# A change to a kernel

A Trainium2 kernel in Tile for eight cores. Each change is traced through the code before it is run; then its result is given, and at the end why.

## The inputs

From the reference program:

~~~python
kernel_name = 'mk_macaron_d1_jaxref_r8_60d043'
_drawn_inputs = setup_float32
def setup_float32(seed: int=0):
    np.random.seed(seed)
    _w = jnp.asarray
    def _L0_attn_setup():
        import jax, jax.numpy as jnp
        import numpy as np
        B, N, DIM = (2, 256, 256)
        HEADS, DIM_HEAD, GQA = (16, 64, 4)
        KV_HEADS = HEADS // GQA
        DIM_INNER = HEADS * DIM_HEAD
        KV_INNER = KV_HEADS * DIM_HEAD
        THETA = 10000.0
        def _rotate_half(t):
            t1, t2 = jnp.split(t, 2, axis=-1)
            return jnp.concatenate([-t2, t1], axis=-1)
        key = jax.random.key(0)
        k1, k2, k3 = jax.random.split(key, 3)
        x = jax.random.normal(k1, (B, N, DIM), dtype=jnp.float32)
        gamma = jnp.ones((DIM,), dtype=jnp.float32)
        w_qkv = jax.random.normal(k2, (DIM, DIM_INNER + 2 * KV_INNER), dtype=jnp.float32) * DIM ** (-0.5)
        w_out = jax.random.normal(k3, (DIM_INNER, DIM), dtype=jnp.float32) * DIM_INNER ** (-0.5)
        return {'x': x, 'gamma': gamma, 'w_qkv': w_qkv, 'w_out': w_out}
    _L0_attn_in = _L0_attn_setup()
    def _L0_ffn_setup():
        import jax, jax.numpy as jnp
        import numpy as np
        DIM_IN = 256
        DIM_HIDDEN = 1024
        key = jax.random.key(0)
        k_x, k_g, k_u, k_d = jax.random.split(key, 4)
        s_in = 1.0 / np.sqrt(DIM_IN)
        s_hid = 1.0 / np.sqrt(DIM_HIDDEN)
        x = jax.random.normal(k_x, (4, 256, DIM_IN), dtype=jnp.float32)
        w_gate = jax.random.uniform(k_g, (DIM_HIDDEN, DIM_IN), jnp.float32, -s_in, s_in)
        w_up = jax.random.uniform(k_u, (DIM_HIDDEN, DIM_IN), jnp.float32, -s_in, s_in)
        w_down = jax.random.uniform(k_d, (DIM_IN, DIM_HIDDEN), jnp.float32, -s_hid, s_hid)
        return {'x': x, 'w_gate': w_gate, 'w_up': w_up, 'w_down': w_down}
    _L0_ffn_in = _L0_ffn_setup()
    _d = {'L0_attn_x': _L0_attn_in['x'], 'L0_attn_gamma': _L0_attn_in['gamma'], 'L0_attn_w_qkv': _L0_attn_in['w_qkv'], 'L0_attn_w_out': _L0_attn_in['w_out'], 'L0_ffn_w_gate': _L0_ffn_in['w_gate'], 'L0_ffn_w_up': _L0_ffn_in['w_up'], 'L0_ffn_w_down': _L0_ffn_in['w_down']}
    _x0 = _d['L0_attn_x']
    _d['L0_attn_x'] = jax.random.normal(jax.random.fold_in(jax.random.key(0), 1), (8, 256, 256), dtype=_x0.dtype)
    del _x0
    return _d
def setup_float32(seed=0):
    import zlib
    import numpy as np
    out = dict(_drawn_inputs(seed))
    spreads = {'L0_attn_gamma': (1.0, 0.2)}
    factors = {}
    for name, (base, spread) in spreads.items():
        noise = np.random.default_rng([zlib.crc32(name.encode()), seed]).standard_normal(out[name].shape)
        drawn = base * np.exp(spread * noise) if base else spread * noise
        out[name] = jnp.asarray(drawn.astype(out[name].dtype))
    for name, factor in factors.items():
        out[name] = (out[name] * factor).astype(out[name].dtype)
    return out
def setup_inputs():
    return {k: jnp.asarray(v).astype(jnp.bfloat16) for k, v in setup_float32(0).items()}
~~~

## The kernel

This version passes the check below.

~~~python
import itertools
import ml_dtypes
import numpy as np
from concourse import mybir
from concourse.libnrt import (
    PhysicalAddress,
    get_dma_mask_from_physical,
    logical_to_physical_core_id,
)
from concourse.masks import make_identity
BF = mybir.dt.bfloat16
F32 = mybir.dt.float32
ALU = mybir.AluOpType
ACT = mybir.ActivationFunctionType
ORDER = (
    "warm.PE.0 fill.PE bn10.V fill.PE fill.PE fill.PE bn11.V Tu.PE.1 fill.PE ag10.V fill.PE "
    "ag11.V fill.PE ve10.V fill.PE eTu.V fill.PE pw10.P Twg0a.PE.2 ve11.V bu.P Twg0b.PE pw11.P "
    "xn10.V T10.PE.3 ewg0.V Td.PE.4 eT10.A Twg1a.PE.5 eTd.A Twg1b.PE xn11.V gf00.PE.6 bd.P "
    "ewg1.V T11.PE.7 uf00.PE.1 sgf00.A gf01.PE.3 eT11.A hf00.V uf01.PE.2 sgf01.A gf10.PE.4 "
    "hf01.V dn10a.PE.0 sgf10.A uf10.PE.5 dn10b.PE wrk.P hf10.V gf11.PE.6 bn20.V uf11.PE.7 "
    "sgf11.A ag20.V xg20.V pw20.P dn11a.PE.1 tbE.A hf11.V rh20.P T20.PE.3 rf20.P rb20.PE.2 "
    "eT20.V dn11b.PE cs0.V x10.A q00.PE.4 bn21.V k0.PE.5 ag21.V eq00.A xg21.V pw21.P q01.PE.6 "
    "ek0.A qc00.V rh21.P T21.PE.7 qs00.P rb21.PE.3 x11.A v0.PE.2 eT21.V eq01.A t20.V q10.PE.0 "
    "t10.V ev0.A qs01.P cs1.V q11.PE.4 eq10.A ks0.V k1.PE.5 kc0.V eq11.A qc01.V rf21.P v1.PE.1 "
    "qc10.V qs10.P ek1.A S000.PE.76 qc11.V ev1.A qs11.V S010.PE.23 t11.V x000.A t21.V S100.PE.04 "
    "x020.A m00.P kc1.V S110.PE.51 ks1.V x010.A m02.V av00.PE.7 x030.A S101.PE.26 m01.P rc00.V "
    "x130.A on00.V av02.PE.3 m03.V x120.A ot00.PE.7 av01.PE.1 rc02.V eo00.V x101.A on02.V "
    "av03.PE.5 pj00.PE.7 x111.A rc03.V rc01.V m10.P S111.PE.32 on03.V x100.A on01.V m11.P "
    "ot03.PE.6 x110.A ot01.PE.5 av10.PE.1 eo03.V x121.A eo01.V ot02.PE.0 av11.PE.4 rc10.V eo02.V "
    "pj01.PE x131.A on10.V m12.P pj02.PE rc11.V tbS.A ot10.PE.6 on11.V pj03.PE m13.P av12.PE.5 "
    "eo10.V bn30.V ot11.PE.3 av13.PE.0 rc12.V ag30.V pj10.PE.1 on12.V x20.A eo11.A ve30.V rc13.V "
    "ot12.PE.2 xm30.V pw30.P pj11.PE on13.V eo12.A T30.PE.4 flag1.V rb30.PE.6 ot13.PE.7 et30.A "
    "pj12.PE eo13.V flagm.PE.5 eT30.V pj13.PE flag2.V gs00.PE.3 bn31.V gs01.PE.2 ag31.V x21.A "
    "ve31.V sgs00.A pw31.P xm31.V us00.PE.0 sgs01.A us01.PE.4 hs00.V T31.PE.7 rb31.PE.6 hs01.V "
    "et31.A dn30a.PE.5 eT31.V dn30b.PE yo0.V "
)
TAIL = (
    "gs10.PE.1 us10.PE.3 sgs10.A gs11.PE.2 hs10.V ubs11.PE.0 sgs11.A uas11.PE.7 dn31p.PE.4 "
    "has11.V hbs11.V dn31q.PE dn31r.PE yo1.V "
)
def input_shard_spec():
    eight = ("core_a", "core_b", "hbm")
    return {
        "L0_attn_x": (eight, None, None),
        "L0_ffn_w_up": (eight, None),
        "L0_ffn_w_down": (None, eight),
    }
def _consts():
    inv = 10000.0 ** (-(np.arange(0, 64, 2, dtype=np.float32) / 64))
    fr = inv[np.arange(128) % 32][:, None] * np.arange(256, dtype=np.float32)[None, :]
    mask = (np.arange(128)[:, None] <= np.arange(128)[None, :]).astype(np.float32)
    return np.concatenate([np.cos(fr), np.sin(fr), mask], axis=1).astype(ml_dtypes.bfloat16)
def kernel(tc, ins, outs):
    nc = tc.nc
    x_d = ins["L0_attn_x"]
    out = outs[0]
    cst_d = nc.inline_tensor(_consts(), name="rope_consts")
    S2 = range(2)
    with (
        tc.sbuf_pool(name="w", bufs=1) as wp,
        tc.psum_pool(name="ps", bufs=1) as pp,
    ):
        def sb(shape, name, dt=BF):
            return wp.tile(shape, dt, name=name)
        def sb2(shape, name, dt=BF):
            return [sb(shape, f"{name}{s}", dt) for s in S2]
        banks = []
        turn = itertools.cycle(range(8))
        def bank(shape, name, dt=F32):
            k = banks.pop(0) if banks else next(turn)
            return pp.tile(shape, dt, name=name, tag=f"b{k}", bufs=1)
        xin = sb([128, 2, 256], "xin")
        wg = sb([128, 8, 256], "wg")
        wu = sb([128, 256], "wu")
        wd = sb([128, 2, 128], "wd")
        uT = sb([128, 2, 128], "uT")
        dT = sb([128, 256], "dT")
        wqkv = sb([128, 2, 1536], "wqkv")
        wo = sb([128, 8, 256], "wo")
        cst = sb([128, 640], "cst")
        gam = sb([128, 256], "gam")
        wgT = sb([128, 2, 1024], "wgT")
        wuT = sb([128, 8, 256], "wuT")
        wdT = sb([128, 8, 256], "wdT")
        wrk = sb([128, 2, 4, 64], "wrk")
        ident = sb([128, 128], "ident")
        ident2 = sb([128, 128], "ident2")
        mhalf = sb([128, 1], "mhalf", F32)
        V = sb([128, 2, 4, 65], "V")
        warm = sb([128, 512], "warm")
        trig2 = cst[:, 0:512].rearrange("p (k t) -> p k t", k=2)
        mask = cst[:, 512:640]
        RMAX = (4 * 1e-5 / 2.56e26) ** -0.5
        wg_d = ins["L0_ffn_w_gate"][:, :].rearrange("(t p) d -> p t d", p=128)
        wo_d = ins["L0_attn_w_out"][:, :].rearrange("(i s kv d) c -> s i d kv c", i=2, s=2, kv=4, d=64)
        gam_d = ins["L0_attn_gamma"][:].unsqueeze(0).to_broadcast([128, 256])
        wqkv_d = ins["L0_attn_w_qkv"][:, :].rearrange("(c p) h -> p c h", p=128)
        nc.sync.dma_start(out=xin[:], in_=x_d[0].rearrange("(s p) d -> p s d", p=128))
        nc.scalar.dma_start(out=wu[:], in_=ins["L0_ffn_w_up"][:, :])
        nc.sync.dma_start(out=wg[:, 0:4, :], in_=wg_d[:, 0:4, :])
        nc.sync.dma_start(out=wg[:, 4:8, :], in_=wg_d[:, 4:8, :])
        nc.sync.dma_start(
            out=wd[:], in_=ins["L0_ffn_w_down"][:, :].rearrange("(c p) h -> p c h", p=128)
        )
        nc.sync.dma_start(out=gam[:], in_=gam_d)
        nc.scalar.preload_act_table(ACT.Silu)
        def later_loads(after):
            loads = [
                nc.sync.dma_start(out=wqkv[:, :, 1024:1536], in_=wqkv_d[:, :, 1024:1536]),
                nc.sync.dma_start(out=cst[:], in_=cst_d[:, :]),
                nc.sync.dma_start(out=wqkv[:, :, 0:1024], in_=wqkv_d[:, :, 0:1024]),
            ]
            for s in S2:
                for i in S2:
                    loads.append(nc.sync.dma_start(
                        out=wo[s * 64 : s * 64 + 64, :, :].rearrange("d (kv i) c -> i d kv c", i=2)[i],
                        in_=wo_d[s, i],
                    ))
            for ld in loads:
                tc.add_manual_dep(
                    ld.ins, after.ins.name,
                    mybir.DependencyInfo(mybir.DependencyClass.Sync, mybir.DependencyReason.DATA),
                    reason="behind the broadcasts")
        NEAR, FAR = range(1, 4), range(4, 8)
        gat = [[sb([128, len(g), 256], f"gat{s}{k}") for k, g in enumerate((NEAR, FAR))] for s in S2]
        landing = [wuT[:], wdT[:]] + [g[:] for p in gat for g in p]
        yo = sb2([128, 256], "yo")
        x1 = sb2([128, 256], "x1")
        x2 = sb2([128, 256], "x2", F32)
        xT1 = sb2([128, 2, 128], "xT1")
        xT2 = sb2([128, 2, 128], "xT2")
        xT3 = sb2([128, 2, 128], "xT3")
        xTc = sb2([128, 2, 128], "xTc")
        rw = sb2([128, 1], "rw", F32)
        rh = {f"{n}{s}": sb([128, 1], f"rh{n}{s}") for n in "23" for s in S2}
        csr = sb2([128, 2, 128], "csr")
        h1 = sb2([128, 8, 128], "h1")
        h2 = sb2([128, 8, 128], "h2")
        qb = sb2([128, 8, 128], "qb")
        kb = sb2([128, 4, 128], "kb")
        qc = sb2([128, 8, 128], "qc")
        qs = sb2([128, 8, 128], "qs")
        kc = sb2([128, 2, 128], "kc")
        ks = sb2([128, 2, 128], "ks")
        t1 = sb2([128, 4, 128], "t1")
        t2 = sb2([128, 4, 128], "t2")
        oT = sb2([128, 8, 128], "oT")
        stt = {f"{n}{s}": sb([128, 6], f"st{n}{s}", F32) for n in "123" for s in S2}
        mvt = {f"{n}{s}": sb([128, 2], f"mv{n}{s}", F32) for n in "123" for s in S2}
        vet = {f"{n}{s}": sb([128, 1], f"ve{n}{s}", F32) for n in "123" for s in S2}
        rst = {f"{n}{s}": sb([128, 1], f"rs{n}{s}", F32) for n in "123" for s in S2}
        xnt = {f"{n}{s}": sb([128, 256], f"xn{n}{s}") for n in "123" for s in S2}
        B = {}
        Pt = {}
        on = {}
        rcall = sb([128, 2, 16], "rcall", F32)
        def copy(e, dst, src):
            return (nc.vector.tensor_copy if e == "V" else nc.scalar.copy)(dst, src)
        def mul(o, a, b, e="V"):
            (nc.gpsimd if e == "P" else nc.vector).tensor_tensor(out=o, in0=a, in1=b, op=ALU.mult)
        def trig(t, s, n):
            return csr[s][:, t, :].unsqueeze(1).to_broadcast([128, n, 128])
        STEP = {}
        SPLIT = ("s11",)
        def step(name, fn):
            STEP[name] = fn
        def f_warm(e):
            B["warm"] = w = bank([128, 512], "warmps")
            for _ in range(4):
                nc.tensor.matmul(w[:], lhsT=warm[:, 0:128], rhs=warm[:], start=True, stop=True)
        step("warm", f_warm)
        step("fill", lambda e: nc.tensor.matmul(
            B["warm"][:, 0:128], lhsT=warm[:, 0:128], rhs=warm[:, 0:128], start=True, stop=True))
        def mk_share(k, src, own, every, sem):
            def tr(e):
                B["T" + k] = tp = bank([128, 256], "T" + k, BF)
                for c in S2:
                    nc.tensor.transpose(tp[:, c * 128 : c * 128 + 128], src[c], ident[:])
            def ev(e):
                i = copy(e, own, B["T" + k][:])
                if k == "d":
                    later_loads(i)
            def send(e):
                inc = cc.remote_dma_broadcast_einops(
                    every[:], own, remote_sem=cc.sems[sem], repeat="R p f -> S p R f")
                cc.wait_inc(cc.sems[sem], inc, acquire=[every[:]])
            step("T" + k, tr)
            step("eT" + k, ev)
            step("b" + k, send)
        mk_share("u", [wu[:, 0:128], wu[:, 128:256]], uT[:].rearrange("p c q -> p (c q)"), wuT, 4)
        mk_share("d", [wd[:, 0, :], wd[:, 1, :]], dT[:], wdT, 5)
        def ln_src(n, s):
            return xin[:, s, :] if n == "1" else B[f"y{1 if n == '2' else 2}{s}"][:]
        def mk_ln(n, s):
            i = f"{n}{s}"
            src = lambda: ln_src(n, s)
            st, mv, ve, rs, xn = stt[i], mvt[i], vet[i], rst[i], xnt[i]
            dst = {"1": xT1, "2": xT2, "3": xTc}[n][s]
            step("bn" + i, lambda e: nc.vector.bn_stats(out=st[:], in_=src()))
            step("ag" + i, lambda e: nc.vector.bn_aggr(out=mv[:], in_=st[:]))
            if n != "2":
                step("ve" + i, lambda e: nc.vector.tensor_scalar_add(ve[:], mv[:, 1:2], 1e-5))
            if n == "1":
                step("xn" + i, lambda e: nc.vector.tensor_scalar(
                    out=xn[:], in0=src(), scalar1=mv[:, 0:1], scalar2=rs[:, 0:1],
                    op0=ALU.subtract, op1=ALU.mult))
            if n == "2":
                step("xg" + i, lambda e: nc.vector.scalar_tensor_tensor(
                    out=xn[:], in0=src(), scalar=mv[:, 0:1], in1=gam[:],
                    op0=ALU.subtract, op1=ALU.mult))
                step("rf" + i, lambda e: nc.gpsimd.tensor_scalar_min(rs[:], rw[s][:], RMAX))
                step("rh" + i, lambda e: nc.gpsimd.tensor_scalar_min(rh[i][:], rw[s][:], RMAX))
            if n == "3":
                step("xm" + i, lambda e: nc.vector.tensor_scalar(
                    out=xn[:], in0=x2[s][:], scalar1=mv[:, 0:1], scalar2=None, op0=ALU.subtract))
            pw_out = {"1": lambda: rs, "2": lambda: rw[s], "3": lambda: rh[i]}[n]()
            pw_in = mv[:, 1:2] if n == "2" else ve[:]
            step("pw" + i, lambda e: nc.gpsimd.tensor_tensor(
                out=pw_out[:], in0=pw_in, in1=mhalf[:], op=ALU.pow))
            def tr(e):
                B["T" + i] = tp = bank([128, 2, 128], "T" + i, BF)
                for c in S2:
                    nc.tensor.transpose(tp[:, c, :], xn[:, c * 128 : c * 128 + 128], ident[:])
            def rb(e):
                B["rb" + i] = bank([128, 128], "rb" + i)
                nc.tensor.matmul(
                    B["rb" + i][:], lhsT=rh[i][:, 0:1].to_broadcast([128, 128]), rhs=ident[:],
                    start=True, stop=True)
            step("T" + i, tr)
            step(("et" if n == "3" else "eT") + i, lambda e: copy(e, dst[:], B["T" + i][:]))
            if n != "1":
                step("rb" + i, rb)
            if n == "2":
                step(f"cs{s}", lambda e: nc.vector.tensor_tensor(
                    out=csr[s][:], in0=trig2[:, :, s * 128 : s * 128 + 128],
                    in1=B["rb" + i][:].unsqueeze(1).to_broadcast([128, 2, 128]), op=ALU.mult))
            if n == "3":
                step("eT" + i, lambda e: nc.vector.tensor_tensor(
                    out=xT3[s][:], in0=xTc[s][:], in1=B["rb" + i][:].unsqueeze(1).to_broadcast([128, 2, 128]),
                    op=ALU.mult))
        for n in "123":
            for s in S2:
                mk_ln(n, s)
        def mk_wgu(k, w, wT, half):
            i = f"w{k}{half}"
            def tr(tiles):
                def f(e):
                    if tiles[0] == 0:
                        B[i] = bank([128, 2, 4, 128], i, BF)
                    for c in S2:
                        for t in tiles:
                            nc.tensor.transpose(
                                B[i][:, c, t, :], w[:, half * 4 + t, c * 128 : c * 128 + 128], ident[:])
                return f
            step("T" + i + "a", tr((0, 1)))
            step("T" + i + "b", tr((2, 3)))
            step("e" + i, lambda e: copy(
                e, wT[:, :, half * 512 : half * 512 + 512],
                B[i][:].rearrange("p c t q -> p c (t q)")))
        for half in S2:
            mk_wgu("g", wg, wgT, half)
        w_g = lambda t, c: wgT[:, c, t * 128 : t * 128 + 128]
        w_u = lambda t, c: wuT[:, t, c * 128 : c * 128 + 128]
        def mk_up(nm, s, xT, h, j):
            i = f"{nm}{s}{j}"
            sg = sb([128, 4, 128], "sg" + i)
            def proj(k, w, a0, n):
                def f(e):
                    B[k + i] = p = bank([128, n, 128], k + i)
                    for a in range(n):
                        t = j * 4 + a0 + a
                        for c in S2:
                            nc.tensor.matmul(
                                p[:, a, :], lhsT=w(t, c), rhs=xT[:, c, :],
                                start=(c == 0), stop=(c == 1))
                return f
            def prod(k, a0, n):
                return lambda e: mul(
                    h[:, j * 4 + a0 : j * 4 + a0 + n, :], B[k + i][:], sg[:, a0 : a0 + n, :])
            step("g" + i, proj("g", w_g, 0, 4))
            step("sg" + i, lambda e: nc.scalar.activation(out=sg[:], in_=B["g" + i][:], func=ACT.Silu))
            if i in SPLIT:
                for k, a0 in (("ua", 0), ("ub", 2)):
                    step(k + i, proj(k, w_u, a0, 2))
                    step("h" + k[1] + i, prod(k, a0, 2))
            else:
                step("u" + i, proj("u", w_u, 0, 4))
                step("h" + i, prod("u", 0, 4))
        for s in S2:
            for j in S2:
                mk_up("f", s, xT1[s], h1[s], j)
                mk_up("s", s, xT3[s], h2[s], j)
        def down(y, h, half, first):
            for t in range(half * 4, half * 4 + 4):
                nc.tensor.matmul(y, lhsT=h[:, t, :], rhs=wdT[:, t, :], start=(first and t == 0), stop=(t == 7))
        def mk_down(s):
            def a1(e):
                B[f"y1{s}"] = bank([128, 256], f"y1{s}")
                y = B[f"y1{s}"][:]
                nc.tensor.matmul(y, lhsT=ident2[:], rhs=xin[:, s, :], start=True, stop=False)
                down(y, h1[s], 0, False)
            def a3(e):
                B[f"y3{s}"] = bank([128, 256], f"y3{s}")
                down(B[f"y3{s}"][:], h2[s], 0, True)
            def part(tiles):
                def f(e):
                    if tiles[0] == 0:
                        B["y31"] = bank([128, 256], "y31")
                    for t in tiles:
                        nc.tensor.matmul(
                            B["y31"][:], lhsT=h2[1][:, t, :], rhs=wdT[:, t, :], start=(t == 0), stop=(t == 7))
                return f
            if s == 1:
                for k, tiles in (("p", (0, 1, 2, 3)), ("q", (4, 5)), ("r", (6, 7))):
                    step("dn31" + k, part(tiles))
            step(f"dn1{s}a", a1)
            step(f"dn1{s}b", lambda e: down(B[f"y1{s}"][:], h1[s], 1, False))
            if s == 0:
                step("dn30a", a3)
                step("dn30b", lambda e: down(B["y30"][:], h2[0], 1, True))
            step(f"yo{s}", lambda e: nc.vector.scalar_tensor_tensor(
                out=yo[s][:], in0=B[f"y3{s}"][:], scalar=0.5, in1=x2[s][:], op0=ALU.mult, op1=ALU.add))
            step(f"x1{s}", lambda e: nc.scalar.activation(
                out=x1[s][:], in_=B[f"y1{s}"][:], func=ACT.Copy, scale=0.5))
            step(f"x2{s}", lambda e: nc.scalar.copy(x2[s][:], B[f"y2{s}"][:]))
        def f_wrk(e):
            for c in S2:
                wk = wqkv[:, c, 1024:1280].rearrange("p (v h d) -> p v h d", v=4, h=2)
                wr = wrk[:, c, :, :].rearrange("p v (h d) -> p v h d", h=2)
                nc.gpsimd.tensor_scalar_mul(wr[:, :, 0, :], wk[:, :, 1, :], -1.0)
                nc.gpsimd.tensor_copy(wr[:, :, 1, :], wk[:, :, 0, :])
        step("wrk", f_wrk)
        def mk_qkv(s):
            def k_(e):
                B[f"k{s}"] = kp = bank([128, 4, 128], f"kp{s}")
                for i in range(4):
                    for c in S2:
                        if i < 2:
                            w = wqkv[:, c, 1024 + i * 128 : 1024 + i * 128 + 128]
                        else:
                            w = wrk[:, c, 2 * (i - 2) : 2 * (i - 2) + 2, :]
                        nc.tensor.matmul(
                            kp[:, i, :], lhsT=w, rhs=xT2[s][:, c, :], start=(c == 0), stop=(c == 1))
            def q_(hf):
                def f(e):
                    B[f"q{s}{hf}"] = qp = bank([128, 4, 128], f"qp{s}{hf}")
                    for i in range(4):
                        t = hf * 4 + i
                        for c in S2:
                            nc.tensor.matmul(
                                qp[:, i, :], lhsT=wqkv[:, c, t * 128 : t * 128 + 128],
                                rhs=xT2[s][:, c, :], start=(c == 0), stop=(c == 1))
                return f
            def v_(e):
                B[f"v{s}"] = vp = bank([128, 4, 64], f"vp{s}")
                for c in S2:
                    nc.tensor.matmul(
                        vp[:], lhsT=xT2[s][:, c, :], rhs=wqkv[:, c, 1280:1536],
                        start=(c == 0), stop=(c == 1))
            step(f"k{s}", k_)
            step(f"ek{s}", lambda e: copy(e, kb[s][:], B[f"k{s}"][:]))
            step(f"t1{s}", lambda e: mul(t1[s][:], kb[s][:], trig(0, s, 4)))
            step(f"t2{s}", lambda e: mul(t2[s][:], kb[s][:], trig(1, s, 4)))
            step(f"kc{s}", lambda e: nc.vector.tensor_tensor(
                out=kc[s][:], in0=t1[s][:, 0:2, :], in1=t2[s][:, 2:4, :], op=ALU.add))
            step(f"ks{s}", lambda e: nc.vector.tensor_tensor(
                out=ks[s][:], in0=t2[s][:, 0:2, :], in1=t1[s][:, 2:4, :], op=ALU.subtract))
            step(f"v{s}", v_)
            def ev(e):
                o, i_, sc = V[:, s, :, 0:64], B[f"v{s}"][:], rst[f"2{s}"][:, 0:1]
                if e == "V":
                    nc.vector.tensor_scalar_mul(o, i_, sc)
                else:
                    nc.scalar.activation(out=o, in_=i_, func=ACT.Copy, scale=sc)
            step(f"ev{s}", ev)
            for hf in S2:
                sl = slice(hf * 4, hf * 4 + 4)
                step(f"q{s}{hf}", q_(hf))
                step(f"eq{s}{hf}", lambda e, hf=hf, sl=sl: copy(e, qb[s][:, sl, :], B[f"q{s}{hf}"][:]))
                step(f"qc{s}{hf}", lambda e, sl=sl: mul(qc[s][:, sl, :], qb[s][:, sl, :], trig(0, s, 4), e))
                step(f"qs{s}{hf}", lambda e, sl=sl: mul(qs[s][:, sl, :], qb[s][:, sl, :], trig(1, s, 4), e))
        def STEP_score(s, u, kt, row_max=None):
                i = f"{s}{u}{kt}"
                sp = [bank([128, 4, 128], f"S{i}{r}") for r in S2]
                for n, (kk, qq) in enumerate(((kc, qc), (ks, qs))):
                    for r in S2:
                        rows = slice(r * 64, r * 64 + 64)
                        nc.tensor.matmul(
                            sp[r][:], lhsT=kk[kt][rows, u, :], rhs=qq[s][rows, u::2, :],
                            start=(n == 0), stop=(n == 1 and row_max is None))
                for r in S2:
                    B[f"S{s}{2 * u + r}{kt}"] = sp[r]
                    if row_max is not None:
                        nc.tensor.matmul(
                            sp[r][:], lhsT=ones[0:16, :], rhs=row_max(2 * u + r), start=False, stop=True)
        def mk_score(s, u, kt):
            step(f"S{s}{u}{kt}", lambda e: STEP_score(s, u, kt))
        def mk_exp(s, kv, kt):
            i = f"{s}{kv}{kt}"
            p = Pt[s, kv, kt] = sb([128, 4, 128], "P" + i)
            step("x" + i, lambda e: nc.scalar.activation(
                out=p[:], in_=B["S" + i][:], func=ACT.Exp, scale=0.125))
            def m(e):
                if e == "P":
                    nc.gpsimd.affine_select(
                        out=p[:], in_=p[:], pattern=[[0, 4], [1, 128]], compare_op=ALU.is_ge,
                        fill=0.0, base=0, channel_multiplier=-1)
                else:
                    mul(p[:], p[:], mask.unsqueeze(1).to_broadcast([128, 4, 128]))
            if kt == s:
                step(f"m{s}{kv}", m)
        def mk_av(s, kv):
            i = f"{s}{kv}"
            rc = rcall[:, s, 4 * kv : 4 * kv + 4].unsqueeze(2)
            o = on[s, kv] = sb([128, 4, 64], "on" + i)
            def av(e):
                B["av" + i] = a = bank([128, 4, 65], "av" + i)
                for j in range(4):
                    for kt in range(s + 1):
                        nc.tensor.matmul(
                            a[:, j, :], lhsT=Pt[s, kv, kt][:, j, :], rhs=V[:, kt, kv, :],
                            start=(kt == 0), stop=(kt == s))
            def ot(e):
                B["ot" + i] = tp = bank([128, 2, 128], "ot" + i, BF)
                for j in S2:
                    nc.tensor.transpose(tp[:, j, :], o[:, 2 * j : 2 * j + 2, :], ident[:])
            def pj(e):
                if kv == 0:
                    B[f"y2{s}"] = bank([128, 256], f"y2{s}")
                y = B[f"y2{s}"][:]
                if kv == 0:
                    nc.tensor.matmul(y, lhsT=ident[:], rhs=x1[s][:], start=True, stop=False)
                for t in (2 * kv, 2 * kv + 1):
                    nc.tensor.matmul(y, lhsT=oT[s][:, t, :], rhs=wo[:, t, :], start=False, stop=(t == 7))
            step("av" + i, av)
            step("rc" + i, lambda e: nc.vector.reciprocal(rc, B["av" + i][:, :, 64:65]))
            step("on" + i, lambda e: mul(o[:], B["av" + i][:, :, 0:64], rc.to_broadcast([128, 4, 64])))
            step("ot" + i, ot)
            step("eo" + i, lambda e: copy(e, oT[s][:, 2 * kv : 2 * kv + 2, :], B["ot" + i][:]))
            step("pj" + i, pj)
        for s in S2:
            mk_down(s)
            mk_qkv(s)
            for kt in range(s + 1):
                for u in S2:
                    mk_score(s, u, kt)
                for kv in range(4):
                    mk_exp(s, kv, kt)
            for kv in range(4):
                mk_av(s, kv)
        step("tbE", lambda e: nc.scalar.preload_act_table(ACT.Exp))
        step("tbS", lambda e: nc.scalar.preload_act_table(ACT.Silu))
        ones = sb([128, 128], "ones")
        fl1 = sb([128, 32], "fl1", F32)
        fl2 = sb([128, 32], "fl2")
        good = sb([1, 1], "good", mybir.dt.int32)
        def f_flag1(e):
            r = rcall[:].rearrange("p s h -> p (s h)")
            nc.vector.tensor_scalar(out=fl1[:], in0=r, scalar1=1e-25, scalar2=None, op0=ALU.is_ge)
            nc.vector.scalar_tensor_tensor(
                out=fl2[:], in0=r, scalar=1e25, in1=fl1[:], op0=ALU.is_le, op1=ALU.mult)
        def f_flagm(e):
            B["flag"] = bank([128, 32], "flag")
            nc.tensor.matmul(B["flag"][:], lhsT=ones[:], rhs=fl2[:], start=True, stop=True)
        def f_flag2(e):
            with nc.allow_low_precision("exact small counts"):
                nc.vector.tensor_reduce(out=good[:], in_=B["flag"][0:1, :], axis=mybir.AxisListType.X, op=ALU.add)
        step("flag1", f_flag1)
        step("flagm", f_flagm)
        step("flag2", f_flag2)
        def fallback():
            negm = sb([128, 128], "negm")
            nc.gpsimd.memset(negm[:], 0.0)
            nc.gpsimd.affine_select(
                out=negm[:], in_=negm[:], pattern=[[-1, 128]], compare_op=ALU.is_ge,
                fill=-3.0e38, base=0, channel_multiplier=1)
            mx = sb([128, 2, 2, 16], "mx", F32)
            mneg = sb([128, 2, 16], "mneg")
            mT = sb([16, 2, 128], "mT")
            mdiag = sb([16, 2, 16, 128], "mdiag")
            for s in S2:
                for kv in range(4):
                    u, r = kv // 2, kv % 2
                    rows = slice(r * 64, r * 64 + 64)
                    for kt in range(s + 1):
                        sp = bank([128, 4, 128], f"N{s}{kv}{kt}")
                        for i in range(4):
                            for n, (kk, qq) in enumerate(((kc, qc), (ks, qs))):
                                nc.tensor.matmul(
                                    sp[:, i, :], lhsT=qq[s][rows, 2 * i + u, :], rhs=kk[kt][rows, u, :],
                                    start=(n == 0), stop=(n == 1))
                        src = sp
                        if kt == s:
                            src = sb([128, 4, 128], f"msk{s}{kv}", F32)
                            nc.vector.tensor_tensor(
                                out=src[:], in0=sp[:], in1=negm[:].unsqueeze(1).to_broadcast([128, 4, 128]),
                                op=ALU.add)
                        nc.vector.tensor_reduce(
                            out=mx[:, s, kt, 4 * kv : 4 * kv + 4], in_=src[:],
                            axis=mybir.AxisListType.X, op=ALU.max)
                if s == 1:
                    nc.vector.tensor_tensor(out=mx[:, 1, 0, :], in0=mx[:, 1, 0, :], in1=mx[:, 1, 1, :], op=ALU.max)
                nc.vector.tensor_scalar_mul(mneg[:, s, :], mx[:, s, 0, :], -1.0)
                tp = bank([16, 128], f"mTp{s}", BF)
                nc.tensor.transpose(tp[:], mneg[:, s, :], ident[:])
                nc.vector.tensor_copy(mT[:, s, :], tp[:])
                mul(mdiag[:, s, :, :], mT[:, s, :].unsqueeze(1).to_broadcast([16, 16, 128]),
                    ident[0:16, 0:16].unsqueeze(2).to_broadcast([16, 16, 128]))
            for s in S2:
                for kt in range(s + 1):
                    for u in S2:
                        STEP_score(s, u, kt, lambda kv: mdiag[:, s, 4 * kv : 4 * kv + 4, :])
                        for kv in (2 * u, 2 * u + 1):
                            STEP[f"x{s}{kv}{kt}"]("A")
                            if kt == s:
                                STEP[f"m{s}{kv}"]("P")
                for kv in range(4):
                    for n, e in (("av", "PE"), ("rc", "V"), ("on", "V"), ("ot", "PE"), ("eo", "V"), ("pj", "PE")):
                        STEP[f"{n}{s}{kv}"](e)
                for n, e in (("bn3", "V"), ("x2", "A"), ("ag3", "V"), ("ve3", "V"), ("pw3", "P"),
                             ("xm3", "V"), ("T3", "PE"), ("et3", "V"), ("rb3", "PE"), ("eT3", "V")):
                    STEP[f"{n}{s}"](e)
            nc.scalar.preload_act_table(ACT.Silu)
            for j in S2:
                for n, e in (("gs", "PE"), ("us", "PE"), ("sgs", "A"), ("hs", "V")):
                    STEP[f"{n}0{j}"](e)
            STEP["dn30a"]("PE")
            STEP["dn30b"]("PE")
            redo = sb([128, 256], "redo")
            nc.vector.scalar_tensor_tensor(
                out=redo[:], in0=B["y30"][:], scalar=0.5, in1=x2[0][:], op0=ALU.mult, op1=ALU.add)
            nc.gpsimd.tensor_copy(yo[0][:], redo[:])
        def run(order):
            for item in order.split():
                name, e, given = (item + ".").split(".")[:3]
                banks[:] = map(int, given)
                STEP[name](e)
            banks.clear()
        def guarded_tail():
            v = nc.values_load(good[0:1, 0:1], min_val=0, max_val=8192)
            with tc.If(v == 128 * 32) as ok:
                run(TAIL)
            with ok.Else():
                fallback()
                run(TAIL)
        with tc.collective(replica_groups=[list(range(8))], shared_outs=landing, sems=6) as cc:
            with tc.manual_schedule(
                engines={
                    mybir.EngineType.PE,
                    mybir.EngineType.Activation,
                    mybir.EngineType.DVE,
                    mybir.EngineType.Pool,
                }
            ):
                nc.vector.memset(warm[:], 0.0)
                make_identity(nc, ident[:])
                nc.gpsimd.memset(ident2[:], 0.0)
                nc.gpsimd.affine_select(
                    out=ident2[:], in_=ident2[:], compare_op=ALU.not_equal, fill=2.0, base=0,
                    pattern=[[-1, 128]], channel_multiplier=1)
                nc.gpsimd.memset(mhalf[:], -0.5)
                nc.gpsimd.memset(ones[:], 1.0)
                nc.gpsimd.memset(V[:, :, :, 64:65], 1.0)
                run(ORDER)
                guarded_tail()
            for arm in tc.SwitchCoreId([mybir.EngineType.Pool, mybir.EngineType.SP, mybir.EngineType.Activation], n=128):
                rank = arm.logical % 8
                root = arm.logical - rank
                phys = lambda lg: logical_to_physical_core_id(lg, arm.node_id_4, trn_type="TRN2")
                if rank:
                    dst = phys(root)
                    pa = PhysicalAddress.from_phys(dst, node_id=arm.node_id_4)
                    k = rank >= 4
                    for s in S2:
                        cc.remote_dma(
                            gat[s][k][:, rank - (4 if k else 1), :], yo[s][:], remote_sem=cc.sems[2 * s + k],
                            pid=pa.pnc, routing_id=pa.rid,
                            dma_engine_mask=get_dma_mask_from_physical(arm.pa.phys, dst),
                        )
                else:
                    cc.wait_entry_barrier(synchronizes=[g[:] for p in gat for g in p])
                    for s in S2:
                        rows = slice(s * 128, s * 128 + 128)
                        nc.scalar.dma_start(out=out[0, rows, :], in_=yo[s][:])
                        for k, g in enumerate((NEAR, FAR)):
                            inc = sum(
                                bin(get_dma_mask_from_physical(phys(root + r), phys(root))).count("1") for r in g
                            )
                            cc.wait_inc(cc.sems[2 * s + k], inc, acquire=[gat[s][k][:]])
                            nc.sync.dma_start(
                                out=out[g[0] : g[-1] + 1, rows, :].rearrange("b p d -> p b d"), in_=gat[s][k][:]
                            )
~~~

## The check

Each version is built for the chip and then run in the instruction-level simulator with its race detector on. The run must end, and the outputs must be finite and agree with the reference within bounds. A version can fail by a data race, a semaphore race, a deadlock, NaN or inf, wrong values, a read of memory that it has not written, or a refusal by the build. The simulator fills memory that was never written with NaN and refuses most reads of bytes that still belong to an earlier tile. Tile gives a tile its slot at its first write; tiles of one tag take their slots in the order in which the code first writes them, while other ready work may be reordered; a deadlock over slots is found when the kernel is built.

## Change 1, to the kernel above

~~~diff
--- before.py
+++ after.py
@@ -13,29 +13,29 @@
 ALU = mybir.AluOpType
 ACT = mybir.ActivationFunctionType
 ORDER = (
-    "warm.PE.0 fill.PE bn10.V fill.PE fill.PE fill.PE bn11.V Tu.PE.1 fill.PE ag10.V fill.PE "
-    "ag11.V fill.PE ve10.V fill.PE eTu.V fill.PE pw10.P Twg0a.PE.2 ve11.V bu.P Twg0b.PE pw11.P "
-    "xn10.V T10.PE.3 ewg0.V Td.PE.4 eT10.A Twg1a.PE.5 eTd.A Twg1b.PE xn11.V gf00.PE.6 bd.P "
-    "ewg1.V T11.PE.7 uf00.PE.1 sgf00.A gf01.PE.3 eT11.A hf00.V uf01.PE.2 sgf01.A gf10.PE.4 "
-    "hf01.V dn10a.PE.0 sgf10.A uf10.PE.5 dn10b.PE wrk.P hf10.V gf11.PE.6 bn20.V uf11.PE.7 "
-    "sgf11.A ag20.V xg20.V pw20.P dn11a.PE.1 tbE.A hf11.V rh20.P T20.PE.3 rf20.P rb20.PE.2 "
-    "eT20.V dn11b.PE cs0.V x10.A q00.PE.4 bn21.V k0.PE.5 ag21.V eq00.A xg21.V pw21.P q01.PE.6 "
-    "ek0.A qc00.V rh21.P T21.PE.7 qs00.P rb21.PE.3 x11.A v0.PE.2 eT21.V eq01.A t20.V q10.PE.0 "
-    "t10.V ev0.A qs01.P cs1.V q11.PE.4 eq10.A ks0.V k1.PE.5 kc0.V eq11.A qc01.V rf21.P v1.PE.1 "
-    "qc10.V qs10.P ek1.A S000.PE.76 qc11.V ev1.A qs11.V S010.PE.23 t11.V x000.A t21.V S100.PE.04 "
-    "x020.A m00.P kc1.V S110.PE.51 ks1.V x010.A m02.V av00.PE.7 x030.A S101.PE.26 m01.P rc00.V "
-    "x130.A on00.V av02.PE.3 m03.V x120.A ot00.PE.7 av01.PE.1 rc02.V eo00.V x101.A on02.V "
-    "av03.PE.5 pj00.PE.7 x111.A rc03.V rc01.V m10.P S111.PE.32 on03.V x100.A on01.V m11.P "
-    "ot03.PE.6 x110.A ot01.PE.5 av10.PE.1 eo03.V x121.A eo01.V ot02.PE.0 av11.PE.4 rc10.V eo02.V "
-    "pj01.PE x131.A on10.V m12.P pj02.PE rc11.V tbS.A ot10.PE.6 on11.V pj03.PE m13.P av12.PE.5 "
-    "eo10.V bn30.V ot11.PE.3 av13.PE.0 rc12.V ag30.V pj10.PE.1 on12.V x20.A eo11.A ve30.V rc13.V "
-    "ot12.PE.2 xm30.V pw30.P pj11.PE on13.V eo12.A T30.PE.4 flag1.V rb30.PE.6 ot13.PE.7 et30.A "
-    "pj12.PE eo13.V flagm.PE.5 eT30.V pj13.PE flag2.V gs00.PE.3 bn31.V gs01.PE.2 ag31.V x21.A "
-    "ve31.V sgs00.A pw31.P xm31.V us00.PE.0 sgs01.A us01.PE.4 hs00.V T31.PE.7 rb31.PE.6 hs01.V "
-    "et31.A dn30a.PE.5 eT31.V dn30b.PE yo0.V "
+    "warm.PE.0 fill.PE bn10.V ra1.PE.1 ra0.PE.2 bn11.V Tu.PE.3 fill.PE ag10.V fill.PE ag11.V "
+    "ve10.V fill.PE fill.PE ve11.V eTu.V pw10.P Twg0a.PE.4 bu.P Twg0b.PE pw11.P xn10.V T10.PE.5 "
+    "ewg0.V Td.PE.6 eT10.A Twg1a.PE.7 eTd.A Twg1b.PE xn11.V gf00.PE.3 bd.P ewg1.V T11.PE.5 "
+    "uf00.PE.4 sgf00.A gf01.PE.6 eT11.A hf00.V uf01.PE.0 sgf01.A gf10.PE.7 hf01.V dn10a.PE "
+    "sgf10.A uf10.PE.3 dn10b.PE hf10.V wrk.P gf11.PE.5 bn20.V uf11.PE.4 sgf11.A ag20.V xg20.V "
+    "dn11a.PE pw20.P tbE.A hf11.V T20.PE.6 rh20.P rf20.P eT20.V rb20.PE.0 dn11b.PE cs0.V x10.A "
+    "q00.PE.7 bn21.V k0.PE.3 ag21.V eq00.A xg21.V pw21.P v0.PE.5 ek0.A rp0.PE.4 qs00.V T21.PE.6 "
+    "rf21.P q01.PE.0 rh21.P x11.A eT21.V qc00.P t20.V ev0.A q11.PE.2 t10.V eq01.A q10.PE.7 ks0.V "
+    "eq11.A kc0.V qc01.P qs01.V rb21.PE.3 k1.PE.6 eq10.A cs1.V S000.PE.15 ek1.A qs11.V qc11.P "
+    "qs10.V S010.PE.02 x010.A t21.V v1.PE.3 t11.V x000.A qc10.P m01.V S110.PE.76 x030.A kc1.V "
+    "ks1.V av01.PE.5 x020.A ev1.V S111.PE.12 m03.P rc01.V x130.A on01.V S101.PE.30 m00.P m02.V "
+    "x120.A ot01.PE.5 x131.A av00.PE.6 av03.PE.7 eo01.V x111.A rc00.V m13.V S100.PE.25 x101.A "
+    "rc03.V on00.V m11.P av02.PE.0 on03.V x121.A ot00.PE.6 av13.PE.3 m10.P rc02.V eo00.V x110.A "
+    "ot03.PE.7 on02.V pj01.PE m12.P pj00.PE eo03.A rc13.V ot02.PE.1 on13.V x100.A av11.PE.6 "
+    "eo02.V pj03.PE tbS.A rc11.V pj02.PE on11.V av10.PE.5 bn30.V ot13.PE.0 ot11.PE.7 rc10.V "
+    "rp1.PE.3 ag30.V av12.PE.2 on10.V x20.A ve30.V eo11.A rc12.V ot10.PE.1 xm30.V pw30.P eo13.A "
+    "on12.V pj11.PE eo10.A T30.PE.6 flag1.V rb30.PE.5 ot12.PE.4 pj10.PE et30.V eo12.A flagm.PE.7 "
+    "pj13.PE eT30.V pj12.PE flag2.V gs00.PE.0 bn31.V gs01.PE.2 ag31.V x21.A ve31.V sgs00.A "
+    "us00.PE.1 pw31.P xm31.V sgs01.A us01.PE.6 hs00.V rb31.PE.4 T31.PE.5 hs01.V et31.A "
+    "dn30a.PE.7 eT31.V dn30b.PE yo0.V "
 )
 TAIL = (
-    "gs10.PE.1 us10.PE.3 sgs10.A gs11.PE.2 hs10.V ubs11.PE.0 sgs11.A uas11.PE.7 dn31p.PE.4 "
+    "gs10.PE.3 us10.PE.0 sgs10.A gs11.PE.2 hs10.V uas11.PE.1 sgs11.A ubs11.PE.5 dn31p.PE.6 "
     "has11.V hbs11.V dn31q.PE dn31r.PE yo1.V "
 )
 def input_shard_spec():
@@ -294,11 +294,6 @@
             for t in range(half * 4, half * 4 + 4):
                 nc.tensor.matmul(y, lhsT=h[:, t, :], rhs=wdT[:, t, :], start=(first and t == 0), stop=(t == 7))
         def mk_down(s):
-            def a1(e):
-                B[f"y1{s}"] = bank([128, 256], f"y1{s}")
-                y = B[f"y1{s}"][:]
-                nc.tensor.matmul(y, lhsT=ident2[:], rhs=xin[:, s, :], start=True, stop=False)
-                down(y, h1[s], 0, False)
             def a3(e):
                 B[f"y3{s}"] = bank([128, 256], f"y3{s}")
                 down(B[f"y3{s}"][:], h2[s], 0, True)
@@ -313,7 +308,7 @@
             if s == 1:
                 for k, tiles in (("p", (0, 1, 2, 3)), ("q", (4, 5)), ("r", (6, 7))):
                     step("dn31" + k, part(tiles))
-            step(f"dn1{s}a", a1)
+            step(f"dn1{s}a", lambda e: down(B[f"y1{s}"][:], h1[s], 0, False))
             step(f"dn1{s}b", lambda e: down(B[f"y1{s}"][:], h1[s], 1, False))
             if s == 0:
                 step("dn30a", a3)
@@ -345,7 +340,7 @@
                 def f(e):
                     B[f"q{s}{hf}"] = qp = bank([128, 4, 128], f"qp{s}{hf}")
                     for i in range(4):
-                        t = hf * 4 + i
+                        t = 2 * i + hf
                         for c in S2:
                             nc.tensor.matmul(
                                 qp[:, i, :], lhsT=wqkv[:, c, t * 128 : t * 128 + 128],
@@ -386,7 +381,7 @@
                     for r in S2:
                         rows = slice(r * 64, r * 64 + 64)
                         nc.tensor.matmul(
-                            sp[r][:], lhsT=kk[kt][rows, u, :], rhs=qq[s][rows, u::2, :],
+                            sp[r][:], lhsT=kk[kt][rows, u, :], rhs=qq[s][rows, 4 * u : 4 * u + 4, :],
                             start=(n == 0), stop=(n == 1 and row_max is None))
                 for r in S2:
                     B[f"S{s}{2 * u + r}{kt}"] = sp[r]
@@ -409,6 +404,16 @@
                     mul(p[:], p[:], mask.unsqueeze(1).to_broadcast([128, 4, 128]))
             if kt == s:
                 step(f"m{s}{kv}", m)
+        done = [0, 0]
+        def mk_resid(s):
+            def r1(e):
+                B[f"y1{s}"] = y = bank([128, 256], f"y1{s}")
+                nc.tensor.matmul(y[:], lhsT=ident2[:], rhs=xin[:, s, :], start=True, stop=False)
+            def r2(e):
+                B[f"y2{s}"] = y = bank([128, 256], f"y2{s}")
+                nc.tensor.matmul(y[:], lhsT=ident[:], rhs=x1[s][:], start=True, stop=False)
+            step(f"ra{s}", r1)
+            step(f"rp{s}", r2)
         def mk_av(s, kv):
             i = f"{s}{kv}"
             rc = rcall[:, s, 4 * kv : 4 * kv + 4].unsqueeze(2)
@@ -425,13 +430,11 @@
                 for j in S2:
                     nc.tensor.transpose(tp[:, j, :], o[:, 2 * j : 2 * j + 2, :], ident[:])
             def pj(e):
-                if kv == 0:
-                    B[f"y2{s}"] = bank([128, 256], f"y2{s}")
-                y = B[f"y2{s}"][:]
-                if kv == 0:
-                    nc.tensor.matmul(y, lhsT=ident[:], rhs=x1[s][:], start=True, stop=False)
+                done[s] += 1
                 for t in (2 * kv, 2 * kv + 1):
-                    nc.tensor.matmul(y, lhsT=oT[s][:, t, :], rhs=wo[:, t, :], start=False, stop=(t == 7))
+                    nc.tensor.matmul(
+                        B[f"y2{s}"][:], lhsT=oT[s][:, t, :], rhs=wo[:, t, :],
+                        start=False, stop=(done[s] % 4 == 0 and t % 2 == 1))
             step("av" + i, av)
             step("rc" + i, lambda e: nc.vector.reciprocal(rc, B["av" + i][:, :, 64:65]))
             step("on" + i, lambda e: mul(o[:], B["av" + i][:, :, 0:64], rc.to_broadcast([128, 4, 64])))
@@ -440,6 +443,7 @@
             step("pj" + i, pj)
         for s in S2:
             mk_down(s)
+            mk_resid(s)
             mk_qkv(s)
             for kt in range(s + 1):
                 for u in S2:
@@ -487,7 +491,7 @@
                         for i in range(4):
                             for n, (kk, qq) in enumerate(((kc, qc), (ks, qs))):
                                 nc.tensor.matmul(
-                                    sp[:, i, :], lhsT=qq[s][rows, 2 * i + u, :], rhs=kk[kt][rows, u, :],
+                                    sp[:, i, :], lhsT=qq[s][rows, 4 * u + i, :], rhs=kk[kt][rows, u, :],
                                     start=(n == 0), stop=(n == 1))
                         src = sp
                         if kt == s:
@@ -514,6 +518,7 @@
                             STEP[f"x{s}{kv}{kt}"]("A")
                             if kt == s:
                                 STEP[f"m{s}{kv}"]("P")
+                STEP[f"rp{s}"]("PE")
                 for kv in range(4):
                     for n, e in (("av", "PE"), ("rc", "V"), ("on", "V"), ("ot", "PE"), ("eo", "V"), ("pj", "PE")):
                         STEP[f"{n}{s}{kv}"](e)
~~~

### Trace

1. Hunks in order.
- ORDER and TAIL: new sequence, new bank digits (tags `b0` to `b7`, bufs=1), new items `ra0`, `ra1`, `rp0`, `rp1`.
- `mk_down`: `a1` goes; `dn1{s}a` now only accumulates into `B["y1s"]`.
- `q_`: `t = 2 * i + hf`, so the slots of `qb/qc/qs` are permuted.
- `STEP_score`: `rhs=qq[s][rows, 4 * u : 4 * u + 4, :]`.
- `mk_resid`: `ra` allocates y1 and opens it with `ident2`; `rp` allocates y2 and opens it with `ident` and `x1`.
- `pj`: no allocation; stop comes from the counter `done[s]`.
- `fallback`: lhsT index `4 * u + i`; `STEP[f"rp{s}"]("PE")` is added before the kv loop.

2. Head mapping. Old slot h held weight tile h, and a score took u::2: u=0 gave 0,2,4,6 and u=1 gave 1,3,5,7. New hf=0 loads t=0,2,4,6 into slots 0..3; hf=1 loads 1,3,5,7 into slots 4..7. The slice 4u:4u+4 gives the same four tiles in the same order. In the fallback, the old `2 * i + u` names tile 2i+u, which now sits in slot 4u+i. The mapping closes, and `oT`/`wo` are untouched.

3. Early banks. warm has bank 0, `ra1` 1, `ra0` 2, Tu 3, Twg0 4, T10 5, Td 6, Twg1 7. gf00 takes 3 after eTu; T11 takes 5 after eT10; uf00 takes 4 after ewg0; gf01 takes 6 after eTd. uf01 takes 0 after the last fill. gf10 takes 7 after ewg1, uf10 takes 3 after sgf00, gf11 5 after eT11, uf11 4 after hf00. T20 takes 6 after sgf01, rb20 0 after hf01. y10 and y11 keep banks 2 and 1, and nothing claims those until later.

4. Does opening y1 early lose a partial sum? `ra1` issues start=True in bank 1, `ra0` in bank 2. The Trainium skill's PSUM page says a first_mm clears bits over the whole bank for the quadrants written, so another group in the same bank would do harm. No other tile is in banks 1 or 2 before x11 and x10. `ident2` is written before `run(ORDER)` and `xin` is a tracked DMA. This closes.

5. Middle banks. q00 7 (after sgf10), k0 3 (hf10), v0 5 (sgf11), rp0 4 (hf11), T21 6 (eT20), q01 0 (cs0), q11 2 (x10 done), q10 7 (eq00), rb21 3 (ek0), k1 6 (eT21). S000 takes 1 and 5: x11 and ev0 precede. S010 takes 0 and 2: eq01 and eq11 precede. v1 takes 3 after cs1. S110 takes 7 and 6 after eq10 and ek1. av01 takes 5 after x010. S111 takes 1 and 2 after x000 and x030. S101 takes 3 and 0 after ev1 and x020. ot01 takes 5 after on01. av00 takes 6 after x130, av03 7 after x120. S100 takes 2 and 5 after x131 and eo01.

6. Late banks. av02 0 (x111), ot00 6 (on00), av13 3 (x101), ot03 7 (on03), ot02 1 (x121), av11 6 (eo00), av10 5 (x110), ot13 0 (on02), ot11 7 (eo03), rp1 3 (on13), av12 2 (x100), ot10 1 (eo02). T30 6 (on11), rb30 5 (on10), ot12 4 (bn30 and x20 precede). flagm 7 (eo11), gs00 0 (eo13), gs01 2 (on12), us00 1 (eo10), us01 6 (et30), rb31 4 (eo12), T31 5 (eT30), dn30a 7 (flag2). TAIL: gs10 3 after x21, us10 0, gs11 2, uas11 1, ubs11 5, dn31p 6, each after its last reader. ORDER holds no slot cycle.

7. Data order in ORDER. S110 needs slots 4..7 of qc/qs[1]; qc11 and qs11 precede. S101 and S100 need qc10 and qs10; both precede. S111 needs kc1 and ks1; both precede. av13 has x130, x131 and m13; av10 has x100, x101 and m10. rp0 follows x10 and rp1 follows x11. bn30 follows pj01, pj00, pj03, pj02, so y20 is complete. All twelve exps lie between tbE and tbS.

8. The stop flag. In ORDER `done[s]` goes 1..4, with stop on the fourth `pj` at odd t. In the fallback it goes 5..8, and 8 % 4 == 0 gives stop again. This closes.

9. Fallback banks. `run` ends with `banks.clear()`, so `fallback` allocates by `next(turn)`, cycling through eight. Which banks do `rp`, `av` and `ot` take? With n the turn position at rp0:
- `rp0`: n (y20, first written here)
- kv 0: av n+1, ot n+2
- kv 1: av n+3, ot n+4
- kv 2: av n+5, ot n+6
- kv 3: av n+7, ot n+8, which is n modulo 8.

`rc`, `on`, `eo` and the new `pj` allocate nothing. So ot03 asks for the same tag as y20.

10. Is y20 finished by then? For kv=3 the order is av, rc, on, ot, eo, pj. `pj` still writes `B["y20"]` after ot03, and `bn30` and `x20` read it later still. With `bufs=1`, ot03's first transpose needs y20's slot released. That release needs pj03; pj03 needs `oT[0][:, 6:8, :]` from eo03; eo03 reads ot03. The cycle is ot03 → release of y20 → pj03 → eo03 → ot03. It does not depend on n.

11. Did the old allocation avoid this? There av00=n, ot00=n+1, y20=n+2 (inside pj00), av01=n+3, ot01=n+4, av02=n+5, ot02=n+6, av03=n+7, ot03=n+8=n, where av00 is already consumed. T30 then took n+1 and rb30 took n+2, after bn30 and x20. That order was sound, and moving y2 to the front of the group brings its own bank round one allocation too soon. s=1 repeats the same nine allocations.

12. Can the branch escape notice because the data never enters it? `with ok.Else(): fallback()` is traced on every build, so its slots must be assigned whatever `good` holds. The tiles of a tag are first written in code order, so the scheduler cannot let a later tile solve it. Other ready work does not break a dependency cycle.

13. Weighing. ORDER, TAIL, the head permutation and the stop counter all check out. The one fault is the cycle over `b{n}` in the fallback, which is certain on every schedule and is met while slots are assigned, before any simulation. The forecast is a slot deadlock at build, with y20 held from `rp0` and ot03 waiting for its bank.

Verdict before the run: it deadlocks (chance of passing: 4 in 100).

### Result

The version deadlocked.

~~~text
concourse.bass_interp.DeadlockException: Deadlock detected!
Tile ot03_1095 (needed by I-1096, InstMatmult from kernel.py::431) is waiting for a slot of tag 'b2' of pool 'ps' (bufs=1); all of that tag's slots are held by y20_1047.
If the tiles on a line above must be live at the same time, raise bufs= for their tag or give some of them another tag.
Core 0, ins I-1097, InstMatmult from kernel.py::431 deadlocked waiting for instruction I-1096, InstMatmult from kernel.py::431 to start in instruction I-1097
Core 0, ins I-1098, InstTensorCopy from kernel.py::158 deadlocked waiting for instruction I-1096, InstMatmult from kernel.py::431 to complete in instruction I-1098
Core 0, ins I-1098, InstTensorCopy from kernel.py::158 deadlocked waiting for instruction I-1097, InstMatmult from kernel.py::431 to complete in instruction I-1098
Core 0, ins I-1099, InstMatmult from kernel.py::435 deadlocked waiting for instruction I-1098, InstTensorCopy from kernel.py::158 to complete in instruction I-1099
Core 0, ins I-1099, InstMatmult from kernel.py::435 deadlocked waiting for instruction I-1097, InstMatmult from kernel.py::431 to start in instruction I-1099
Core 0, ins I-1100, InstMatmult from kernel.py::435 deadlocked waiting for instruction I-1098, InstTensorCopy from kernel.py::158 to complete in instruction I-1100
Core 0, ins I-1100, InstMatmult from kernel.py::435 deadlocked waiting for instruction I-1099, InstMatmult from kernel.py::435 to start in instruction I-1100
Core 0, ins I-1101, InstBNStats from kernel.py::199 deadlocked waiting for instruction I-1100, InstMatmult from kernel.py::435 to complete in instruction I-1101
Core 0, ins I-1101, InstBNStats from kernel.py::199 deadlocked waiting for instruction I-1098, InstTensorCopy from kernel.py::158 to start in instruction I-1101
Core 0, ins I-1102, InstTensorCopy from kernel.py::320 deadlocked waiting for instruction I-1101, 
~~~

## Trying a fix

Steps 9 and 10 found it: `y20_1047` holds `b2` from `rp0`, and `ot03_1095`, eight allocations later, waits at I-1096; eo03 (I-1098) and pj03 (I-1099, I-1100) wait behind it. The repair opens y2 in the fallback just before the first `pj`, for both `s`.

~~~diff
--- before.py
+++ after.py
@@ -519,7 +519,8 @@
                             if kt == s:
                                 STEP[f"m{s}{kv}"]("P")
-                STEP[f"rp{s}"]("PE")
                 for kv in range(4):
                     for n, e in (("av", "PE"), ("rc", "V"), ("on", "V"), ("ot", "PE"), ("eo", "V"), ("pj", "PE")):
+                        if kv == 0 and n == "pj":
+                            STEP[f"rp{s}"]("PE")
                         STEP[f"{n}{s}{kv}"](e)
                 for n, e in (("bn3", "V"), ("x2", "A"), ("ag3", "V"), ("ve3", "V"), ("pw3", "P"),
~~~

Eighteen fallback banks precede av00, so av00 takes `b2`, ot00 `b3`, y20 `b4`, and ot03 returns to `b2`, which on00 has freed. T30 takes `b3`; rb30 takes `b4` after bn30 and x20. For s=1, y21 has `b7` and ot13 reuses av10's `b5`; rb31 reuses `b7` after x21. The allocation count is unchanged. The remaining risk is a fault in the new ORDER that the build error hid; its traced dependencies make that unlikely. Chance of passing: 90 in 100.

The patched version passed the check.

The pass confirms that the slots now resolve in both arms and that the values agree with the reference; the patched version was not run on a chip. The patch cures the fault. It gives up the early opening of y2 in the fallback only, while ORDER keeps `rp0` and `rp1`. The printed result does not show data entering the Else arm, so the fallback's values are unproven.

## Why change 1 failed

The rule comes from `bank`, which gives each PSUM tile a tag with `bufs=1`: a tile must not be live across the allocation that brings its own tag round, if its last uses depend on that new tile or stand behind its first write in an engine's fixed order. Before the change, y2 was allocated inside the first `pj`, after av and ot of kv 0, so the eighth allocation after av of kv 0 fell on that already consumed tile.

On a chip. The build stops while the instructions are being ordered, so no program exists and nothing reaches a chip.

The trace in hindsight. Steps 9 and 10 decided it, and step 11's old layout matches the repair. Recounted, the positions n to n+8 of step 9 hold. Step 9 left n open; it is 18, so b2, as printed. The result settles step 12, that the Else arm must be given slots at build. The patched version's pass supports the closures in steps 2 to 8 for ORDER and TAIL, whose lines it keeps. The fallback halves of steps 2 and 8 would be tested for values only by data that enters the Else arm.

To carry over. When a change allocates a long-lived tile earlier, or adds allocations during its life, in code that rotates `bufs=1` tags, count the allocations up to its last use, including in a fallback path that reuses the steps without the hand-set banks.
